# A change to a kernel

A Trainium2 kernel in raw Bass. Each change is traced through the code before it is run; then its result is given, and at the end why.

## The inputs

From the reference program:

~~~python
kernel_name = 'mk_adaln_d1_jaxref_r4_f2e7a4'
~~~

The reference program's inputs, by name, type and shape:

~~~text
L0_attn_x: float32 [2, 2048, 256]
L0_attn_Wq: float32 [256, 256]
L0_attn_Wk: float32 [256, 256]
L0_attn_Wv: float32 [256, 256]
L0_attn_Wm1: float32 [64, 256]
L0_attn_bm1: float32 [64]
L0_attn_Wm2: float32 [16, 64]
L0_attn_bm2: float32 [16]
L0_attn_Wproj: float32 [256, 256]
L0_attn_Wfc: float32 [1024, 256]
L0_attn_Wcp: float32 [256, 1024]
L0_ffn_enc_w: float32 [256, 512]
L0_ffn_enc_b: float32 [512]
L0_ffn_s2c_w: float32 [512, 64]
L0_ffn_s2c_b: float32 [64]
L0_ffn_r_w1: float32 [64, 64]
L0_ffn_r_b1: float32 [64]
L0_ffn_r_w2: float32 [64, 8]
L0_ffn_r_b2: float32 [8]
L0_ffn_e_w1: float32 [8, 64, 256]
L0_ffn_e_b1: float32 [8, 256]
L0_ffn_e_w2: float32 [8, 256, 64]
L0_ffn_e_b2: float32 [8, 64]
L0_ffn_c2s_w: float32 [64, 512]
L0_ffn_c2s_b: float32 [512]
L0_ffn_dec_w: float32 [512, 256]
L0_ffn_dec_b: float32 [256]
L0_ffn_ln_g: float32 [256]
L0_ffn_ln_b: float32 [256]
L0_c: float32 [2, 256]
L0_wmod: float32 [256, 1536]
~~~

## The kernel

This version passes the check below. Parts that the changes do not touch are left out, as marked.

~~~python
import numpy as np
import concourse.bass as bass
from concourse import mybir
from contextlib import ExitStack
BATCH, SEQ, C = 2, 2048, 256
HEADS, HD = 16, 16
HID = 64
FF = 1024
ENC = 512
MOE = 64
NE = 8
EH = 256
P = 128
BLK = 512
NBLK = BATCH * SEQ // BLK
NT = BLK // P
CH = 32
NC = BLK // CH
CT = P // CH
LN_EPS = 1e-5
RMS_EPS = float(np.finfo(np.float32).eps)
WEIGHTS = [
    ("wq", 128, 2 * C), ("wkv", 128, 2 * 2 * C), ("wm1", 128, 2 * HID), ("wm2", 65, HEADS),
    ("wproj", 128, 2 * C), ("wfc", 128, 2 * FF), ("wcp", 128, 8 * C), ("enc", 128, 2 * ENC),
    ("s2c", 128, 4 * MOE), ("rw1", 64, 64), ("rw2", 65, NE), ("ew1", 65, NE * EH),
    ("ew2", 128, 2 * NE * MOE), ("eb2", 8, MOE), ("c2s", 64, ENC), ("dec", 128, 4 * C), ("decb", 1, C),
    ("bm1", 64, 1), ("bm2", 16, 1), ("encb", 128, 4), ("s2cb", 64, 1), ("rb1", 64, 1), ("c2sb", 128, 4),
]
CONSTS = [
    ("ident", 128, 128), ("headblk", 128, 128), ("later", 128, 128), ("eye32", 128, CH), ("pair", 128, 2),
    ("selP", 16, 2 * 128), ("tie", 128, NE * NE), ("inchunk", 16, BLK),
    ("neghalf", 128, NT), ("chunk", 128, CT), ("ones", 1, 128),
]
SETUP = [("wmod", 128, 2 * 6 * C), ("lng", 128, C), ("lnb", 128, C), ("cT", 128, 2 * BATCH)]
def offsets(table):
    out, at = {}, 0
    for name, parts, cols in table:
        out[name] = (at, parts, cols)
        at += cols
    return out, at
WOFF, WCOLS = offsets(WEIGHTS)
COFF, CCOLS = offsets(CONSTS)
SOFF, SCOLS = offsets(SETUP)
G_PE = ["xT0", "xT1", "m1", "q0", "q1", "kv0", "kv1", "kv2", "kv3", "zf", "zt", "kT0", "kT1", "P0", "P1",
        "dk0", "dk1", "dk2", "dk3", "scores", "U0", "U1", "Y0", "Y1", "Y2", "Y3",
        "proj0", "proj1", "y2a", "y2b"]
G_ACT = ["hT0", "hT1", "m1s", "q0", "q1", "gf", "gt", "kT0", "kT1", "Ae0", "Ae1", "Ae2", "Ae3", "yT0", "yT1",
         "y2T0", "y2T1", "sq"]
G_DVE = ["stats", "mv", "xn", "kv0", "kv1", "kv2", "kv3", "df", "dt", "d0", "d1", "P", "pend", "qP",
         "D0", "D1", "D2", "D3", "A0", "A1", "A2", "A3"] \
    + [f"S{c}" for c in range(2 * NC)] + ["y2a", "y2b"]
G_POOL = ["var", "rstd", "Qx", "B0", "B1", "B2", "B3", "G0", "G1", "G2", "G3", "Ks0", "Ks1", "Ks2", "Ks3",
          "Vx0", "Sm0", "Sm1", "Sm2", "Vx1", "Sm3", "Vx2", "Vx3"]
F_PE = [f"fc{m}" for m in range(8)] + [f"cp{i}" for i in range(4)] + ["hT0", "hT1"] \
    + [f"enc{m}" for m in range(4)] + ["s2c", "r1", "contK", "r2", "cT"] \
    + ["sp0"] + [s for e in range(NE) for s in ([f"sp{e + 1}"] if e < NE - 1 else []) + [f"e1_{2 * e}", f"e1_{2 * e + 1}"]
                 + ([f"e2_{e - 1}"] if e else [])] \
    + [f"e2_{NE - 1}"] + [f"c2s{m}" for m in range(4)] + [f"dec{i}" for i in range(4)]
F_ACT = [f"relu{m}" for m in range(8)] + ["hT0", "hT1"] + [f"enc{m}" for m in range(4)] \
    + ["cont", "rh", "contK", "w1", "cT"] + [f"eh{m}" for m in range(16)] + ["mT"] + [f"ra{m}" for m in range(4)] \
    + [f"dec{i}" for i in range(4)]
F_DVE = ["ms", "r2"] + [f"sq{m}" for m in range(8)] + [f"t{i}" for i in range(4)] \
    + ["tg", "x1", "stats", "mv", "xn", "L", "gt", "eq", "eqm", "rank4", "rank", "top1", "top2", "l1", "l2m", "l2", "diff",
       "w2", "c1", "c2", "comb"] + [f"ce{e}" for e in range(NE)] + ["stats3", "mv3", "dn", "g3", "out"]
F_POOL = ["var", "rstd", "x1b"] + [f"cs{e}" for e in range(NE)] + ["var3", "rstd3"]
def done(steps, n, name):
    return n * len(steps) + steps.index(name) + 1
def build(nc, x, w_d, c_d, s_d, out):
    f32 = mybir.dt.float32
    ALU, ACT, AX = mybir.AluOpType, mybir.ActivationFunctionType, mybir.AxisListType
    ctx = ExitStack()
    with ctx:
        def sb(name, shape):
            return ctx.enter_context(nc.sbuf_tensor(name, shape, f32))
        def sem(name):
            return ctx.enter_context(nc.semaphore(name))
        W = sb("W", [P, WCOLS])
        K = sb("K", [P, CCOLS])
        def w(name):
            at, parts, cols = WOFF[name]
            return W[0:parts, at:at + cols]
        def k(name):
            at, parts, cols = COFF[name]
            return K[0:parts, at:at + cols]
# ... lines 85 to 87 left out
        wproj = w("wproj").rearrange("p (k m) -> p k m", k=2)
        wfc = w("wfc").rearrange("p (k m) -> p k m", k=2)
        wcp = w("wcp").rearrange("p (k m) -> p k m", k=8)
# ... lines 91 to 95 left out
        ident = k("ident")
# ... lines 97 to 104 left out
        rstd = sb("rstd", [P, NT])
        m1s = sb("m1s", [65, BLK])
        qs = sb("qs", [P, 2, BLK])
        Qx = sb("Qx", [P, 2, 2, BLK])
        kv = sb("kv", [P, NT, 2 * C])
# ... lines 110 to 112 left out
        gf = sb("gf", [16, BLK])
# ... lines 114 to 116 left out
        gt = sb("gt", [P, NT, HEADS])
        dt = sb("dt", [P, NT, HEADS])
        pend = sb("pend", [P, 2, NC])
        BA = sb("BA", [P, NT, HEADS, CH])
        D = sb("D", [P, NT, HEADS, CH])
        S = sb("S", [P, NC, 2, P])
        carry = [sb(f"carry{b}", [P, 2, P]) for b in range(BATCH)]
        Vx = sb("Vx", [P, 2, 8 * (P + HD)])
        vx_diag = Vx[:, :, :].rearrange("p a (h m) -> p a h m", h=8)[:, :, :, 0:HD]
        Aexp = [sb(f"Aexp{i}", [P, HEADS, P]) for i in range(2)]
        y2T = sb("y2T", [P, 2, BLK])
        y2 = sb("y2", [P, NT, C])
        Ks = y2
        sumsq = sb("sumsq", [P, NT])
        ms = sb("ms", [P, NT])
        r2 = sb("r2", [P, NT])
        R = sb("R", [P, 8, BLK])
# ... lines 134 to 139 left out
        cont = sb("cont", [65, BLK])
        rh = sb("rh", [65, BLK])
        L = sb("L", [P, NT, NE])
# ... lines 143 to 146 left out
        sc = sb("sc", [P, 6, NT])
        lm = sb("lm", [P, NT, NE])
        comb = sb("comb", [P, NT, NE])
        cT = R[0:NE, 3, :]
        ce = h2T
        contK = R[:, 0, 0:NT * (MOE + 1)].rearrange("p (i m) -> p i m", i=NT)
        cs = [R[:, 1 + a, 0:NT * (MOE + 1)].rearrange("p (i m) -> p i m", i=NT) for a in range(2)]
        mT = rh[0:MOE, :]
        dec = xn2
        res = x1
        pg_all = ctx.enter_context(nc.psum_tensor("pg", [P, 4, BLK], f32))
        pg = [pg_all[:, i, :] for i in range(4)]
        pf = [ctx.enter_context(nc.psum_tensor(f"pf{i}", [P, BLK], f32)) for i in range(4)]
        loaded = sem("loaded")
        mod_loaded = sem("mod_loaded")
        x_loaded = [sem(f"x_loaded{i}") for i in range(2)]
        stored = sem("stored")
        zeroed = sem("zeroed")
        setup_act, setup_dve, setup_pe = sem("setup_act"), sem("setup_dve"), sem("setup_pe")
        g_pe, g_act, g_dve, g_pool = sem("g_pe"), sem("g_act"), sem("g_dve"), sem("g_pool")
        f_pe, f_act, f_dve, f_pool = sem("f_pe"), sem("f_act"), sem("f_dve"), sem("f_pool")
        SETUP_DVE = 30
# ... lines 169 to 173 left out
        cTs = s_all[:, 0:4]
        silu = s_all[:, 4:8]
        silu_bc = BA[:, 0, :, :].rearrange("p a b -> p (a b)").rearrange("p (k b m) -> p k b m", k=2, b=2)
        ORDER = ["G0", "F1", "G1", "F2", "F3", "G2", "F4", "G3", "F5", "G5", "F6", "G6", "F7", "G7", "F8", "G8", "G9",
                 "F9", "X0", "G10", "X1", "G10b", "X2", "G11", "X3", "X4", "G13", "X5", "X6", "G14", "X7", "X8",
                 "F20", "F21"]
        def steps(eng, emit):
            def step(ng, nf, pg_, pf_):
                for part in ORDER:
                    if part[0] == "G" and ng is not None:
                        emit(part, ng, pg_)
                    if part[0] != "G" and nf is not None:
                        emit(part, nf, pf_)
            step(0, None, 0, None)
            step(1, 0, 1, 0)
            with eng.Fori(0, NBLK // 2 - 1) as j:
                step(j * 2 + 2, j * 2 + 1, 0, 1)
                step(j * 2 + 3, j * 2 + 2, 1, 0)
            step(None, NBLK - 1, None, 1)
        carried = [0]
        def carry_wait(eng):
            if eng is nc.tensor:
                nc.tensor.ldweights(K[:, 0:64].bitcast(mybir.dt.bfloat16), tile_position=(0, 0))
            elif eng is nc.vector:
                nc.vector.memset(idle[:, 0:1], 0.0)
            else:
                carried[0] = carried[0] % 15 + 1
                nc.gpsimd.tensor_tensor(idle[:, carried[0]:carried[0] + 1], K[:, 0:1], K[:, 0:1], ALU.add)
        def first(n):
            return isinstance(n, int) and n == 0
        def x_count(n, b):
            return (n // 2 + 1) * 16 if isinstance(n, int) else (n - b) * 8 + 16
        block = ctx.enter_context(nc.Block())
        @block.sync
        def _(sp):
            xv = x.rearrange("b (t i p) c -> b t p i c", p=P, i=NT)
            ov = out.rearrange("b (t i p) c -> b t p i c", p=P, i=NT)
            def load_x(t, b):
                sp.dma_start(xin[b][:, :, :], xv[b, t, :, :, :]).then_inc(x_loaded[b], 16)
            def store(n, t, b):
                sp.wait_ge(f_dve, done(F_DVE, n, "out"))
                sp.dma_start(ov[b, t, :, :, :], res[:, :, :]).then_inc(stored, 16)
            sp.dma_start(s_all[:, 0:4], s_d[:, SOFF["cT"][0]:SOFF["cT"][0] + 4]).then_inc(mod_loaded, 16)
            sp.dma_start(wm_v, s_d[:, 0:12 * C]).then_inc(mod_loaded, 16)
            sp.dma_start(S[:, 12:14, :, :].rearrange("p a b c -> p (a b c)"), s_d[:, 12 * C:14 * C]).then_inc(mod_loaded, 16)
            load_x(0, 0)
            sp.dma_start(K[:, :], c_d).then_inc(loaded, 16)
            cut = WOFF["wfc"][0]
            sp.dma_start(W[:, 0:cut], w_d[:, 0:cut]).then_inc(loaded, 16)
            sp.dma_start(W[:, cut:WCOLS], w_d[:, cut:WCOLS]).then_inc(loaded, 16)
            load_x(0, 1)
            with sp.Fori(0, SEQ // BLK - 1) as t:
                for b in range(BATCH):
# ... lines 227 to 233 left out
        def _(pe):
            mm = nc.tensor.matmul
            def tr(out_, in_):
                return nc.tensor.transpose(out_, in_, ident[0:in_.shape[0], 0:in_.shape[0]])
# ... lines 238 to 247 left out
                        last = mm(pg[1 + b][:, a * C:(a + 1) * C], silu_bc[:, kk, b, :],
                                  wmod[:, kk, which * C:(which + 1) * C], start=(kk == 0), stop=(kk == 1))
            last.then_inc(setup_pe, 1)
            pe.wait_ge(loaded, 48)
            pe.wait_ge(setup_dve, SETUP_DVE)
            def before(n, sem_, table, name):
                if not first(n):
                    pe.wait_ge(sem_, done(table, n - 1, name))
            def emit(part, n, b):
# ... lines 257 to 319 left out
                if part in ("G8", "G9"):
                    u = int(part == "G9")
                    pe.wait_ge(g_pool, done(G_POOL, n, f"Ks{2 * u + 1}"))
                    pe.wait_ge(g_dve, done(G_DVE, n, f"S{NC - 1}" if u else "A3"))
                    for ii in range(2):
                        i = 2 * u + ii
                        for h in range(2):
                            for c in range(CT):
                                rows = slice(c * CH, (c + 1) * CH)
                                last = mm(pg[c][:, ii * C + h * P:ii * C + (h + 1) * P], Ks[rows, i, h * P:(h + 1) * P],
                                          kv[rows, i, C + h * P:C + (h + 1) * P], start=True, stop=True)
                    last.then_inc(g_pe, 1)
                if part in ("G10", "G11"):
                    u = int(part == "G11")
                    if u == 0:
                        pe.wait_ge(g_dve, done(G_DVE, n, f"S{2 * NC - 1}"))
                    for i in (2 * u, 2 * u + 1):
                        pe.wait_ge(g_pool, done(G_POOL, n, f"Vx{i}" if i else "Sm0"))
                        pe.wait_ge(g_act, done(G_ACT, n, f"Ae{i}"))
                        for h in range(2):
                            for c in range(CT):
                                t0 = i * P + c * CH
                                mm(pg[h][:, t0:t0 + CH], S[:, i * CT + c, h, :], qs[:, h, t0:t0 + CH],
                                   start=(c == 0), stop=False, skip_group_check=True)
                            for a in range(8 * h, 8 * h + 8):
                                last = mm(pg[h][:, i * P:(i + 1) * P], Vx[:, h, (a % 8) * P:(a % 8 + 1) * P], Aexp[i % 2][:, a, :],
                                          start=False, stop=(a == 8 * h + 7), skip_group_check=True)
                        last.then_inc(g_pe, 1)
                if part == "G13":
                    pe.wait_ge(g_act, done(G_ACT, n, "yT1"))
                    for h in range(2):
# ... lines 351 to 361 left out
                            last.then_inc(g_pe, 1)
                if part in ("F1", "F2"):
                    if part == "F1":
                        pe.wait_ge(g_act, done(G_ACT, n, "y2T1"))
                        before(n, f_act, F_ACT, "dec3")
                    for m in (range(4) if part == "F1" else range(4, 8)):
                        if m >= 4:
# ... lines 369 to 404 left out
                if part == "F8":
                    pe.wait_ge(f_act, done(F_ACT, n, "rh"))
                    for i in range(NT):
                        last = mm(pf[2][:, i * 65:(i + 1) * 65], cont[:, i * P:(i + 1) * P], ident[0:65, 0:65],
                                  is_transpose=True)
                    last.then_inc(f_pe, 1)
                    for i in range(NT):
                        last = mm(pf[0][:, i * NE:(i + 1) * NE], rh[:, i * P:(i + 1) * P], w("rw2"),
                                  start=True, stop=True)
                    last.then_inc(f_pe, 1)
                if part == "F9":
                    pe.wait_ge(f_dve, done(F_DVE, n, "comb"))
                    for i in range(NT):
                        last = tr(pf[1][0:NE, i * P:(i + 1) * P], comb[:, i, :])
                    last.then_inc(f_pe, 1)
                    pe.wait_ge(f_act, done(F_ACT, n, "cT"))
                def scaled(e):
                    if e:
                        pe.wait_ge(f_dve, done(F_DVE, n, f"ce{e - 1}"))
                    pe.wait_ge(f_pool, done(F_POOL, n, f"cs{e}"))
                    for i in range(NT):
                        last = tr(pf[0][0:MOE + 1, i * P:(i + 1) * P], cs[e % 2][:, i, :])
                    last.then_inc(f_pe, 1)
                def second(e):
                    for m in range(2):
                        pe.wait_ge(f_act, done(F_ACT, n, f"eh{2 * e + m}"))
                        last = mm(pf[3][0:MOE, :], we2[:, m, e, :], R[:, 4 + (2 * e + m) % 4, :],
                                  start=(e == 0 and m == 0), stop=False)
                    return last
                if part[0] == "X":
                    e = int(part[1:])
                    if e == 0:
                        scaled(0)
                    if e < NE - 1:
                        scaled(e + 1)
                    if e < NE:
                        pe.wait_ge(f_dve, done(F_DVE, n, f"ce{e}"))
                        for m in range(2):
# ... lines 443 to 467 left out
        def _(act):
            A = nc.scalar.activation
            act.wait_ge(mod_loaded, 48)
            A(silu, cTs, ACT.Sigmoid).then_inc(setup_act, 1)
            act.wait_ge(loaded, 48)
            act.wait_ge(setup_dve, SETUP_DVE)
            def before(n, sem_, table, name):
                if not first(n):
                    act.wait_ge(sem_, done(table, n - 1, name))
            def emit(part, n, b):
                if part == "G1":
                    before(n, g_pe, G_PE, "proj1")
                    before(n, g_act, G_ACT, "sq")
# ... lines 481 to 490 left out
                if part == "G3":
# ... lines 492 to 495 left out
                    for h, bank in ((0, 3), (1, 0)):
                        act.wait_ge(g_pe, done(G_PE, n, f"kT{h}"))
                        A(kT[:, h, :], pg[bank][:, :], ACT.Copy).then_inc(g_act, 1)
                if part in ("G7", "G8", "G10b"):
                    for i in {"G7": [0], "G8": [1], "G10b": [2, 3]}[part]:
                        act.wait_ge(g_dve, done(G_DVE, n, f"A{i}"))
                        if i >= 2:
                            act.wait_ge(g_pe, done(G_PE, n, f"Y{i - 2}"))
                        else:
                            before(n, g_pe, G_PE, f"Y{i + 2}")
                        for c in range(CT):
                            last = A(Aexp[i % 2][:, :, c * CH:(c + 1) * CH], BA[:, i, :, :], ACT.Copy,
                                     scale=k("chunk")[:, c:c + 1])
                        last.then_inc(g_act, 1)
                if part == "G11":
                    act.wait_ge(g_pe, done(G_PE, n, "Y3"))
                    for h in range(2):
                        A(hT[:, h, :], pg[h][:, :], ACT.Copy).then_inc(g_act, 1)
# ... lines 514 to 525 left out
                    last.then_inc(g_act, 1)
                if part in ("F1", "F2"):
                    if part == "F1":
                        before(n, f_pe, F_PE, "dec3")
                    for m in (range(4) if part == "F1" else range(4, 8)):
                        act.wait_ge(f_pe, done(F_PE, n, f"fc{m}"))
                        A(R[:, m, :], pf[m % 4][:, :], ACT.Relu).then_inc(f_act, 1)
# ... lines 533 to 545 left out
                    act.wait_ge(f_pe, done(F_PE, n, "r1"))
                    A(rh[0:64, :], pf[3][0:64, :], ACT.Relu, bias=w("rb1")).then_inc(f_act, 1)
                if part == "F8":
                    act.wait_ge(f_pe, done(F_PE, n, "contK"))
                    A(contK[:, :, :].rearrange("p i m -> p (i m)"), pf[2][:, 0:NT * 65], ACT.Copy).then_inc(f_act, 1)
                    act.wait_ge(f_dve, done(F_DVE, n, "diff"))
                    A(sc[:, 3, :], sc[:, 2, :], ACT.Sigmoid).then_inc(f_act, 1)
                if part == "F9":
                    act.wait_ge(f_pe, done(F_PE, n, "cT"))
                    A(cT, pf[1][0:NE, :], ACT.Copy).then_inc(f_act, 1)
                if part[0] == "X" and int(part[1:]) < NE:
                    e = int(part[1:])
                    for m in (2 * e, 2 * e + 1):
# ... lines 559 to 575 left out
        def _(dve):
            V = nc.vector
            made = [0]
            def setup(ins):
                made[0] += 1
                ins.then_inc(setup_dve, 1)
                dve.wait_ge(setup_dve, made[0])
# ... lines 583 to 598 left out
                    setup(V.scalar_tensor_tensor(dst[:, :], sgn, -1.0, mag, ALU.add, ALU.mult))
                setup(V.tensor_tensor(gscale[b][:, :], gshift[b][:, :], lng, ALU.mult))
                setup(V.tensor_tensor(gshift[b][:, :], gshift[b][:, :], lnb, ALU.mult))
            for t_ in (m1s, cont, rh):
                V.memset(t_[64:65, :], 1.0)
            V.memset(carry[0][:, :, :].rearrange("p a b -> p (a b)"), 0.0)
            setup(V.memset(carry[1][:, :, :].rearrange("p a b -> p (a b)"), 0.0))
            assert made[0] == SETUP_DVE
            dve.wait_ge(loaded, 48)
            def before(n, sem_, table, name):
                if not first(n):
                    dve.wait_ge(sem_, done(table, n - 1, name))
            def mine(table, n, name):
                dve.wait_ge(g_dve if table is G_DVE else f_dve, done(table, n, name))
            def emit(part, n, b):
# ... lines 614 to 669 left out
                if part in ("G8", "G9"):
# ... lines 671 to 674 left out
                    for c in range(NC // 2 * u, NC // 2 * (u + 1)):
                        ii, cc = (c // CT) % 2, c % CT
                        for h in range(2):
                            if c:
                                mine(G_DVE, n, f"S{2 * (c - 1) + h}")
                            src = S[:, c, h, :] if c else carry[b][:, h, :]
                            dst = S[:, c + 1, h, :] if c < NC - 1 else carry[b][:, h, :]
                            V.scalar_tensor_tensor(dst, src, pend[:, h, c:c + 1], pg[cc][:, ii * C + h * P:ii * C + (h + 1) * P],
                                                   ALU.mult, ALU.add).then_inc(g_dve, 1)
                if part == "G14":
                    for a in range(2):
# ... lines 686 to 722 left out
                if part == "F8":
# ... lines 724 to 751 left out
                    V.tensor_tensor(comb[:, :, :], top[:, 1, :, :], sc[:, 4, :].unsqueeze(2).to_broadcast([P, NT, NE]), ALU.mult).then_inc(f_dve, 1)
                    mine(F_DVE, n, "c2")
                    V.tensor_tensor(comb[:, :, :], comb[:, :, :], lm[:, :, :], ALU.add).then_inc(f_dve, 1)
                if part[0] == "X":
                    e = int(part[1:])
                    for ee in ([0, 1] if e == 0 else [e + 1] if e < NE - 1 else []):
                        dve.wait_ge(f_pe, done(F_PE, n, f"sp{ee}"))
                        if ee >= 2:
                            dve.wait_ge(f_pe, done(F_PE, n, f"e1_{2 * (ee - 2) + 1}"))
                        V.tensor_copy(ce[0:65, ee % 2, :], pf[0][0:65, :]).then_inc(f_dve, 1)
                if part == "F21":
                    for i in range(NT):
                        dve.wait_ge(f_act, done(F_ACT, n, f"dec{i}"))
# ... lines 765 to 783 left out
        def _(pool):
            G = nc.gpsimd
            G.memset(Vx[:, :, :].rearrange("p a b -> p (a b)"), 0.0).then_inc(zeroed, 1)
            pool.wait_ge(zeroed, 1)
            pool.wait_ge(loaded, 48)
            pool.wait_ge(setup_dve, SETUP_DVE)
            def before(n, sem_, table, name):
                if not first(n):
                    pool.wait_ge(sem_, done(table, n - 1, name))
            def rsqrt(mv_, out_, eps, table, sem_, n, a):
                G.tensor_scalar(out_[:, :], mv_[:, :, 1], eps, None, ALU.add).then_inc(sem_, 1)
                pool.wait_ge(sem_, done(table, n, a))
                G.tensor_tensor(out_[:, :], out_[:, :], k("neghalf"), ALU.pow).then_inc(sem_, 1)
            def spread_v(n, i):
                if i:
                    pool.wait_ge(g_pe, done(G_PE, n, f"Y{i - 1}"))
                else:
                    before(n, g_pe, G_PE, "Y3")
                carry_wait(nc.gpsimd)
                G.tensor_scalar(vx_diag, kv[:, i, C:2 * C].rearrange("p (a h d) -> p a h d", a=2, h=8), 1.0, 0.0,
                                ALU.mult, ALU.add).then_inc(g_pool, 1)
            def emit(part, n, b):
# ... lines 806 to 832 left out
                def keep_blocks(i):
                    blk = k("headblk").unsqueeze(1)
                    lo = i * CT
                    if i == 0:
                        lo = 1
                        G.tensor_tensor(S[:, 0, :, :], carry[b][:, :, :], blk.to_broadcast([P, 2, P]), ALU.mult)
                    pool.wait_ge(g_dve, done(G_DVE, n, f"S{2 * CT * i + 2 * CT - 1}"))
                    hi = (i + 1) * CT
                    v = S[:, lo:hi, :, :].rearrange("p c h m -> p (c h) m")
                    G.tensor_tensor(v, v, blk.to_broadcast([P, 2 * (hi - lo), P]), ALU.mult).then_inc(g_pool, 1)
                if part == "G7":
                    spread_v(n, 0)
                if part == "G9":
                    keep_blocks(0)
                    keep_blocks(1)
                if part == "G10":
                    keep_blocks(2)
                    spread_v(n, 1)
                    keep_blocks(3)
                if part == "G10b":
                    spread_v(n, 2)
                if part == "G11":
                    spread_v(n, 3)
                if part == "F3":
                    pool.wait_ge(f_dve, done(F_DVE, n, "mv"))
# ... lines 858 to 860 left out
                    pool.wait_ge(f_dve, done(F_DVE, n, "xn"))
                    G.tensor_tensor(x1[:, :, :], x1[:, :, :], gshift[b][:, :].unsqueeze(1).to_broadcast([P, NT, C]),
                                    ALU.add).then_inc(f_pool, 1)
                if part[0] == "X":
                    e = int(part[1:])
                    for ee in ([0, 1] if e == 0 else [e + 1] if e < NE - 1 else []):
                        if ee == 0:
                            pool.wait_ge(f_act, done(F_ACT, n, "contK"))
                            pool.wait_ge(f_dve, done(F_DVE, n, "comb"))
                        if ee >= 2:
                            pool.wait_ge(f_pe, done(F_PE, n, f"sp{ee - 2}"))
                        G.tensor_tensor(cs[ee % 2][:, :, :], contK[:, :, :],
                                        comb[:, :, ee:ee + 1].to_broadcast([P, NT, MOE + 1]), ALU.mult).then_inc(f_pool, 1)
                if part == "F21":
                    pool.wait_ge(f_dve, done(F_DVE, n, "mv3"))
                    carry_wait(nc.gpsimd)
                    rsqrt(mv2, rstd2, LN_EPS, F_POOL, f_pool, n, "var3")
            steps(pool, emit)
def pack(table, offs, cols, arrays):
    out = np.zeros((P, cols), np.float32)
    for name, parts, n in table:
        out[0:parts, offs[name][0]:offs[name][0] + n] = arrays[name].reshape(parts, n)
    return out
def kernel(**inputs):
# ... lines 885 to 888 left out
    ff = {n[len("L0_ffn_"):]: v for n, v in a.items() if n.startswith("L0_ffn_")}
    def rows(m, k=P):
        m = np.ascontiguousarray(m)
        return m.reshape(-1, k, m.shape[-1]).transpose(1, 0, 2)
    def under(m, bias):
        return np.concatenate([m, bias[..., None, :]], axis=-2)
    weights = {
        "wq": rows(at["Wq"].T), "wkv": rows(np.concatenate([at["Wk"].T, at["Wv"].T], axis=1)), "wm1": rows(at["Wm1"].T),
        "wm2": under(at["Wm2"].T, at["bm2"]), "wproj": rows(at["Wproj"].T), "wfc": rows(at["Wfc"].T),
        "wcp": rows(at["Wcp"].T), "enc": rows(ff["enc_w"]), "s2c": rows(ff["s2c_w"]), "rw1": ff["r_w1"],
        "rw2": under(ff["r_w2"], ff["r_b2"]), "ew1": under(ff["e_w1"], ff["e_b1"]).transpose(1, 0, 2),
        "ew2": ff["e_w2"].reshape(NE, 2, P, MOE).transpose(2, 1, 0, 3), "eb2": ff["e_b2"], "c2s": ff["c2s_w"],
        "dec": rows(ff["dec_w"]), "decb": ff["dec_b"], "bm1": at["bm1"], "bm2": at["bm2"],
        "encb": ff["enc_b"].reshape(4, P).T, "s2cb": ff["s2c_b"], "rb1": ff["r_b1"], "c2sb": ff["c2s_b"].reshape(4, P).T,
    }
# ... lines 904 to 908 left out
        "tie": np.broadcast_to(np.arange(NE)[None, :] < np.arange(NE)[:, None], (P, NE, NE)),
        "inchunk": np.broadcast_to(np.arange(BLK) % CH != 0, (16, BLK)), "neghalf": np.full((P, NT), -0.5),
        "chunk": p // CH == np.arange(CT)[None, :], "ones": np.ones((1, P)),
    }
    consts = {n: np.asarray(v, np.float32) for n, v in consts.items()}
    setup = {
        "wmod": rows(a["L0_wmod"]), "lng": np.broadcast_to(ff["ln_g"], (P, C)), "lnb": np.broadcast_to(ff["ln_b"], (P, C)),
# ... lines 916 to 920 left out
    args = [nc.dram_tensor(n, v.shape, mybir.dt.float32, kind="ExternalInput").ap() for n, v in arrays.items()]
    out = nc.dram_tensor("out", (BATCH, SEQ, C), mybir.dt.float32, kind="ExternalOutput").ap()
# ... lines 923 to 926 left out
~~~

## The check

Each version is built for the chip and then run in the instruction-level simulator with its race detector on. The run must end, and the outputs must be finite and agree with the reference within bounds. A version can fail by a data race, a semaphore race, a deadlock, NaN or inf, wrong values, a read of memory that it has not written, or a refusal by the build. The simulator fills memory that was never written with NaN and refuses most reads of bytes that still belong to an earlier tile. The race detector takes semaphore waits and drains, with what follows from them, as order. Queue order serves between TensorE's matmuls and transposes, except in the row-tile case below; on another engine it does not order a compute instruction's write after an earlier compute instruction's read, whatever the distance. It also counts as data races, when nothing orders them, two engines on one PSUM bank and 32-partition quadrant, reads included; two matmuls from different row tiles of one tiling mode into one bank and quadrant; and two Pool instructions in which different Q7 cores both read or both write the same 16 partitions, the cores being counted from each operand's start partition. A wait on an engine's compute instruction covers its earlier compute instructions. Most reads of SBUF or PSUM bytes last written under another tensor's name are refused, padding included.

## Change 1, to the kernel above

~~~diff
--- before.py
+++ after.py
@@ -21,15 +21,15 @@
 RMS_EPS = float(np.finfo(np.float32).eps)
 WEIGHTS = [
     ("wq", 128, 2 * C), ("wkv", 128, 2 * 2 * C), ("wm1", 128, 2 * HID), ("wm2", 65, HEADS),
-    ("wproj", 128, 2 * C), ("wfc", 128, 2 * FF), ("wcp", 128, 8 * C), ("enc", 128, 2 * ENC),
+    ("wproj", 128, 2 * C), ("bm1", 64, 1), ("bm2", 16, 1), ("wfc", 128, 2 * FF), ("wcp", 128, 8 * C), ("enc", 128, 2 * ENC),
     ("s2c", 128, 4 * MOE), ("rw1", 64, 64), ("rw2", 65, NE), ("ew1", 65, NE * EH),
-    ("ew2", 128, 2 * NE * MOE), ("eb2", 8, MOE), ("c2s", 64, ENC), ("dec", 128, 4 * C), ("decb", 1, C),
-    ("bm1", 64, 1), ("bm2", 16, 1), ("encb", 128, 4), ("s2cb", 64, 1), ("rb1", 64, 1), ("c2sb", 128, 4),
+    ("ew2", 128, 2 * NE * MOE), ("eb2", 16, MOE), ("c2s", 64, ENC), ("dec", 128, 4 * C), ("decb", 1, C),
+    ("encb", 128, 4), ("s2cb", 64, 1), ("rb1", 64, 1), ("c2sb", 128, 4),
 ]
 CONSTS = [
     ("ident", 128, 128), ("headblk", 128, 128), ("later", 128, 128), ("eye32", 128, CH), ("pair", 128, 2),
     ("selP", 16, 2 * 128), ("tie", 128, NE * NE), ("inchunk", 16, BLK),
-    ("neghalf", 128, NT), ("chunk", 128, CT), ("ones", 1, 128),
+    ("neghalf", 128, NT), ("chunk", 128, CT), ("ones", 1, 128), ("expert", 16, NE),
 ]
 SETUP = [("wmod", 128, 2 * 6 * C), ("lng", 128, C), ("lnb", 128, C), ("cT", 128, 2 * BATCH)]
 def offsets(table):
@@ -44,29 +44,29 @@
 G_PE = ["xT0", "xT1", "m1", "q0", "q1", "kv0", "kv1", "kv2", "kv3", "zf", "zt", "kT0", "kT1", "P0", "P1",
         "dk0", "dk1", "dk2", "dk3", "scores", "U0", "U1", "Y0", "Y1", "Y2", "Y3",
         "proj0", "proj1", "y2a", "y2b"]
-G_ACT = ["hT0", "hT1", "m1s", "q0", "q1", "gf", "gt", "kT0", "kT1", "Ae0", "Ae1", "Ae2", "Ae3", "yT0", "yT1",
+G_ACT = ["hT0", "hT1", "m1s", "q0", "q1", "gf", "gt", "kT0", "kT1", "Vm0", "Vm1", "Ae0", "Vm2", "Vm3", "Ae1", "Ae2", "Ae3", "yT0", "yT1",
          "y2T0", "y2T1", "sq"]
 G_DVE = ["stats", "mv", "xn", "kv0", "kv1", "kv2", "kv3", "df", "dt", "d0", "d1", "P", "pend", "qP",
          "D0", "D1", "D2", "D3", "A0", "A1", "A2", "A3"] \
     + [f"S{c}" for c in range(2 * NC)] + ["y2a", "y2b"]
 G_POOL = ["var", "rstd", "Qx", "B0", "B1", "B2", "B3", "G0", "G1", "G2", "G3", "Ks0", "Ks1", "Ks2", "Ks3",
-          "Vx0", "Sm0", "Sm1", "Sm2", "Vx1", "Sm3", "Vx2", "Vx3"]
+          "Vx0", "Sm0", "Vx1", "Sm1", "Vx2", "Sm2", "Sm3", "Vx3"]
 F_PE = [f"fc{m}" for m in range(8)] + [f"cp{i}" for i in range(4)] + ["hT0", "hT1"] \
-    + [f"enc{m}" for m in range(4)] + ["s2c", "r1", "contK", "r2", "cT"] \
+    + [f"enc{m}" for m in range(4)] + ["s2c", "r1", "r2", "cT"] \
     + ["sp0"] + [s for e in range(NE) for s in ([f"sp{e + 1}"] if e < NE - 1 else []) + [f"e1_{2 * e}", f"e1_{2 * e + 1}"]
                  + ([f"e2_{e - 1}"] if e else [])] \
     + [f"e2_{NE - 1}"] + [f"c2s{m}" for m in range(4)] + [f"dec{i}" for i in range(4)]
 F_ACT = [f"relu{m}" for m in range(8)] + ["hT0", "hT1"] + [f"enc{m}" for m in range(4)] \
-    + ["cont", "rh", "contK", "w1", "cT"] + [f"eh{m}" for m in range(16)] + ["mT"] + [f"ra{m}" for m in range(4)] \
+    + ["cont", "rh", "w1", "cT"] + [f"eh{m}" for m in range(16)] + ["mT"] + [f"ra{m}" for m in range(4)] \
     + [f"dec{i}" for i in range(4)]
 F_DVE = ["ms", "r2"] + [f"sq{m}" for m in range(8)] + [f"t{i}" for i in range(4)] \
     + ["tg", "x1", "stats", "mv", "xn", "L", "gt", "eq", "eqm", "rank4", "rank", "top1", "top2", "l1", "l2m", "l2", "diff",
-       "w2", "c1", "c2", "comb"] + [f"ce{e}" for e in range(NE)] + ["stats3", "mv3", "dn", "g3", "out"]
-F_POOL = ["var", "rstd", "x1b"] + [f"cs{e}" for e in range(NE)] + ["var3", "rstd3"]
+       "w2", "c1", "c2", "comb", "chi", "clo"] + [f"ce{e}" for e in range(NE)] + ["stats3", "mv3", "dn", "g3", "out"]
+F_POOL = ["var", "rstd", "x1b", "var3", "rstd3"]
 def done(steps, n, name):
     return n * len(steps) + steps.index(name) + 1
 def build(nc, x, w_d, c_d, s_d, out):
-    f32 = mybir.dt.float32
+    f32, f32r = mybir.dt.float32, mybir.dt.float32r
     ALU, ACT, AX = mybir.AluOpType, mybir.ActivationFunctionType, mybir.AxisListType
     ctx = ExitStack()
     with ctx:
@@ -123,7 +123,8 @@
         carry = [sb(f"carry{b}", [P, 2, P]) for b in range(BATCH)]
         Vx = sb("Vx", [P, 2, 8 * (P + HD)])
         vx_diag = Vx[:, :, :].rearrange("p a (h m) -> p a h m", h=8)[:, :, :, 0:HD]
-        Aexp = [sb(f"Aexp{i}", [P, HEADS, P]) for i in range(2)]
+        Aexp = sb("Aexp", [P, HEADS, P])
+        Vm = [sb(f"Vm{i}", [P, CT, C]) for i in range(2)]
         y2T = sb("y2T", [P, 2, BLK])
         y2 = sb("y2", [P, NT, C])
         Ks = y2
@@ -147,17 +148,18 @@
         sc = sb("sc", [P, 6, NT])
         lm = sb("lm", [P, NT, NE])
         comb = sb("comb", [P, NT, NE])
-        cT = R[0:NE, 3, :]
+        parts16 = sb("parts16", [P, NT, 2, NE])
+        sel16 = sb("sel16", [16, NE])
+        cTr = sb("cTr", [16, BLK])
+        cT = cTr[:, :]
         ce = h2T
-        contK = R[:, 0, 0:NT * (MOE + 1)].rearrange("p (i m) -> p i m", i=NT)
-        cs = [R[:, 1 + a, 0:NT * (MOE + 1)].rearrange("p (i m) -> p i m", i=NT) for a in range(2)]
         mT = rh[0:MOE, :]
         dec = xn2
         res = x1
         pg_all = ctx.enter_context(nc.psum_tensor("pg", [P, 4, BLK], f32))
         pg = [pg_all[:, i, :] for i in range(4)]
         pf = [ctx.enter_context(nc.psum_tensor(f"pf{i}", [P, BLK], f32)) for i in range(4)]
-        loaded = sem("loaded")
+        const_loaded, gla_loaded, ffn_loaded = sem("const_loaded"), sem("gla_loaded"), sem("ffn_loaded")
         mod_loaded = sem("mod_loaded")
         x_loaded = [sem(f"x_loaded{i}") for i in range(2)]
         stored = sem("stored")
@@ -174,9 +176,9 @@
         cTs = s_all[:, 0:4]
         silu = s_all[:, 4:8]
         silu_bc = BA[:, 0, :, :].rearrange("p a b -> p (a b)").rearrange("p (k b m) -> p k b m", k=2, b=2)
-        ORDER = ["G0", "F1", "G1", "F2", "F3", "G2", "F4", "G3", "F5", "G5", "F6", "G6", "F7", "G7", "F8", "G8", "G9",
-                 "F9", "X0", "G10", "X1", "G10b", "X2", "G11", "X3", "X4", "G13", "X5", "X6", "G14", "X7", "X8",
-                 "F20", "F21"]
+        ORDER = ["G0", "F1", "G1", "F2", "F3", "G2", "F4", "G3", "F5", "G5", "F6", "G6", "F7", "F8", "G7", "G8",
+                 "F9", "X0", "G9", "X1", "GY0", "X2", "GY1", "X3", "GY2", "X4", "GY3", "X5", "G13", "X6", "G14", "X7",
+                 "X8", "F20", "F21"]
         def steps(eng, emit):
             def step(ng, nf, pg_, pf_):
                 for part in ORDER:
@@ -217,10 +219,10 @@
             sp.dma_start(wm_v, s_d[:, 0:12 * C]).then_inc(mod_loaded, 16)
             sp.dma_start(S[:, 12:14, :, :].rearrange("p a b c -> p (a b c)"), s_d[:, 12 * C:14 * C]).then_inc(mod_loaded, 16)
             load_x(0, 0)
-            sp.dma_start(K[:, :], c_d).then_inc(loaded, 16)
+            sp.dma_start(K[:, :], c_d).then_inc(const_loaded, 16)
             cut = WOFF["wfc"][0]
-            sp.dma_start(W[:, 0:cut], w_d[:, 0:cut]).then_inc(loaded, 16)
-            sp.dma_start(W[:, cut:WCOLS], w_d[:, cut:WCOLS]).then_inc(loaded, 16)
+            sp.dma_start(W[:, 0:cut], w_d[:, 0:cut]).then_inc(gla_loaded, 16)
+            sp.dma_start(W[:, cut:WCOLS], w_d[:, cut:WCOLS]).then_inc(ffn_loaded, 16)
             load_x(0, 1)
             with sp.Fori(0, SEQ // BLK - 1) as t:
                 for b in range(BATCH):
@@ -248,7 +250,8 @@
                         last = mm(pg[1 + b][:, a * C:(a + 1) * C], silu_bc[:, kk, b, :],
                                   wmod[:, kk, which * C:(which + 1) * C], start=(kk == 0), stop=(kk == 1))
             last.then_inc(setup_pe, 1)
-            pe.wait_ge(loaded, 48)
+            pe.wait_ge(const_loaded, 16)
+            pe.wait_ge(gla_loaded, 16)
             pe.wait_ge(setup_dve, SETUP_DVE)
             def before(n, sem_, table, name):
                 if not first(n):
@@ -323,28 +326,26 @@
                     pe.wait_ge(g_dve, done(G_DVE, n, f"S{NC - 1}" if u else "A3"))
                     for ii in range(2):
                         i = 2 * u + ii
+                        pe.wait_ge(g_act, done(G_ACT, n, f"Vm{i}"))
                         for h in range(2):
-                            for c in range(CT):
-                                rows = slice(c * CH, (c + 1) * CH)
-                                last = mm(pg[c][:, ii * C + h * P:ii * C + (h + 1) * P], Ks[rows, i, h * P:(h + 1) * P],
-                                          kv[rows, i, C + h * P:C + (h + 1) * P], start=True, stop=True)
+                            last = mm(pg[2 * ii + h][:, :], Ks[:, i, h * P:(h + 1) * P], Vm[ii][:, :, h * P:(h + 1) * P],
+                                      start=True, stop=True)
                     last.then_inc(g_pe, 1)
-                if part in ("G10", "G11"):
-                    u = int(part == "G11")
-                    if u == 0:
+                if part[0:2] == "GY":
+                    i = int(part[2])
+                    if i == 0:
                         pe.wait_ge(g_dve, done(G_DVE, n, f"S{2 * NC - 1}"))
-                    for i in (2 * u, 2 * u + 1):
-                        pe.wait_ge(g_pool, done(G_POOL, n, f"Vx{i}" if i else "Sm0"))
-                        pe.wait_ge(g_act, done(G_ACT, n, f"Ae{i}"))
-                        for h in range(2):
-                            for c in range(CT):
-                                t0 = i * P + c * CH
-                                mm(pg[h][:, t0:t0 + CH], S[:, i * CT + c, h, :], qs[:, h, t0:t0 + CH],
-                                   start=(c == 0), stop=False, skip_group_check=True)
-                            for a in range(8 * h, 8 * h + 8):
-                                last = mm(pg[h][:, i * P:(i + 1) * P], Vx[:, h, (a % 8) * P:(a % 8 + 1) * P], Aexp[i % 2][:, a, :],
-                                          start=False, stop=(a == 8 * h + 7), skip_group_check=True)
-                        last.then_inc(g_pe, 1)
+                    pe.wait_ge(g_pool, done(G_POOL, n, ("Sm0", "Sm1", "Sm2", "Vx3")[i]))
+                    pe.wait_ge(g_act, done(G_ACT, n, f"Ae{i}"))
+                    for h in range(2):
+                        for c in range(CT):
+                            t0 = i * P + c * CH
+                            mm(pg[h][:, t0:t0 + CH], S[:, i * CT + c, h, :], qs[:, h, t0:t0 + CH],
+                               start=(c == 0), stop=False, skip_group_check=True)
+                        for a in range(8 * h, 8 * h + 8):
+                            last = mm(pg[h][:, i * P:(i + 1) * P], Vx[:, h, (a % 8) * P:(a % 8 + 1) * P], Aexp[:, a, :],
+                                      start=False, stop=(a == 8 * h + 7), skip_group_check=True)
+                    last.then_inc(g_pe, 1)
                 if part == "G13":
                     pe.wait_ge(g_act, done(G_ACT, n, "yT1"))
                     for h in range(2):
@@ -362,6 +363,8 @@
                             last.then_inc(g_pe, 1)
                 if part in ("F1", "F2"):
                     if part == "F1":
+                        if first(n):
+                            pe.wait_ge(ffn_loaded, 16)
                         pe.wait_ge(g_act, done(G_ACT, n, "y2T1"))
                         before(n, f_act, F_ACT, "dec3")
                     for m in (range(4) if part == "F1" else range(4, 8)):
@@ -405,26 +408,20 @@
                 if part == "F8":
                     pe.wait_ge(f_act, done(F_ACT, n, "rh"))
                     for i in range(NT):
-                        last = mm(pf[2][:, i * 65:(i + 1) * 65], cont[:, i * P:(i + 1) * P], ident[0:65, 0:65],
-                                  is_transpose=True)
-                    last.then_inc(f_pe, 1)
-                    for i in range(NT):
                         last = mm(pf[0][:, i * NE:(i + 1) * NE], rh[:, i * P:(i + 1) * P], w("rw2"),
                                   start=True, stop=True)
                     last.then_inc(f_pe, 1)
                 if part == "F9":
-                    pe.wait_ge(f_dve, done(F_DVE, n, "comb"))
-                    for i in range(NT):
-                        last = tr(pf[1][0:NE, i * P:(i + 1) * P], comb[:, i, :])
+                    pe.wait_ge(f_dve, done(F_DVE, n, "clo"))
+                    for i in range(NT):
+                        last = tr(pf[1][0:2 * NE, i * P:(i + 1) * P], parts16[:, i, :, :].rearrange("p a e -> p (a e)"))
                     last.then_inc(f_pe, 1)
                     pe.wait_ge(f_act, done(F_ACT, n, "cT"))
-                def scaled(e):
+                def spread(e):
                     if e:
                         pe.wait_ge(f_dve, done(F_DVE, n, f"ce{e - 1}"))
-                    pe.wait_ge(f_pool, done(F_POOL, n, f"cs{e}"))
-                    for i in range(NT):
-                        last = tr(pf[0][0:MOE + 1, i * P:(i + 1) * P], cs[e % 2][:, i, :])
-                    last.then_inc(f_pe, 1)
+                    mm(pf[0][:, :], sel16[:, e:e + 1].to_broadcast([16, P]).bitcast(f32r), cT.bitcast(f32r),
+                       start=True, stop=True).then_inc(f_pe, 1)
                 def second(e):
                     for m in range(2):
                         pe.wait_ge(f_act, done(F_ACT, n, f"eh{2 * e + m}"))
@@ -434,9 +431,9 @@
                 if part[0] == "X":
                     e = int(part[1:])
                     if e == 0:
-                        scaled(0)
+                        spread(0)
                     if e < NE - 1:
-                        scaled(e + 1)
+                        spread(e + 1)
                     if e < NE:
                         pe.wait_ge(f_dve, done(F_DVE, n, f"ce{e}"))
                         for m in range(2):
@@ -469,11 +466,21 @@
             A = nc.scalar.activation
             act.wait_ge(mod_loaded, 48)
             A(silu, cTs, ACT.Sigmoid).then_inc(setup_act, 1)
-            act.wait_ge(loaded, 48)
+            act.wait_ge(const_loaded, 16)
+            act.wait_ge(gla_loaded, 16)
             act.wait_ge(setup_dve, SETUP_DVE)
             def before(n, sem_, table, name):
                 if not first(n):
                     act.wait_ge(sem_, done(table, n - 1, name))
+            def mask_v(n, i):
+                for c in range(CT):
+                    last = A(Vm[i % 2][:, c, :], kv[:, i, C:2 * C], ACT.Copy, scale=k("chunk")[:, c:c + 1])
+                last.then_inc(g_act, 1)
+            def expand(n, i):
+                act.wait_ge(g_dve, done(G_DVE, n, f"A{i}"))
+                for c in range(CT):
+                    last = A(Aexp[:, :, c * CH:(c + 1) * CH], BA[:, i, :, :], ACT.Copy, scale=k("chunk")[:, c:c + 1])
+                last.then_inc(g_act, 1)
             def emit(part, n, b):
                 if part == "G1":
                     before(n, g_pe, G_PE, "proj1")
@@ -496,18 +503,20 @@
                     for h, bank in ((0, 3), (1, 0)):
                         act.wait_ge(g_pe, done(G_PE, n, f"kT{h}"))
                         A(kT[:, h, :], pg[bank][:, :], ACT.Copy).then_inc(g_act, 1)
-                if part in ("G7", "G8", "G10b"):
-                    for i in {"G7": [0], "G8": [1], "G10b": [2, 3]}[part]:
-                        act.wait_ge(g_dve, done(G_DVE, n, f"A{i}"))
-                        if i >= 2:
-                            act.wait_ge(g_pe, done(G_PE, n, f"Y{i - 2}"))
-                        else:
-                            before(n, g_pe, G_PE, f"Y{i + 2}")
-                        for c in range(CT):
-                            last = A(Aexp[i % 2][:, :, c * CH:(c + 1) * CH], BA[:, i, :, :], ACT.Copy,
-                                     scale=k("chunk")[:, c:c + 1])
-                        last.then_inc(g_act, 1)
-                if part == "G11":
+                    act.wait_ge(g_dve, done(G_DVE, n, "kv3"))
+                    before(n, g_pe, G_PE, "U1")
+                    mask_v(n, 0)
+                    mask_v(n, 1)
+                if part == "G8":
+                    before(n, g_pe, G_PE, "Y3")
+                    expand(n, 0)
+                    act.wait_ge(g_pe, done(G_PE, n, "U0"))
+                    mask_v(n, 2)
+                    mask_v(n, 3)
+                if part in ("GY0", "GY1", "GY2"):
+                    act.wait_ge(g_pe, done(G_PE, n, f"Y{part[2]}"))
+                    expand(n, int(part[2]) + 1)
+                if part == "GY3":
                     act.wait_ge(g_pe, done(G_PE, n, "Y3"))
                     for h in range(2):
                         A(hT[:, h, :], pg[h][:, :], ACT.Copy).then_inc(g_act, 1)
@@ -526,6 +535,8 @@
                     last.then_inc(g_act, 1)
                 if part in ("F1", "F2"):
                     if part == "F1":
+                        if first(n):
+                            act.wait_ge(ffn_loaded, 16)
                         before(n, f_pe, F_PE, "dec3")
                     for m in (range(4) if part == "F1" else range(4, 8)):
                         act.wait_ge(f_pe, done(F_PE, n, f"fc{m}"))
@@ -546,13 +557,11 @@
                     act.wait_ge(f_pe, done(F_PE, n, "r1"))
                     A(rh[0:64, :], pf[3][0:64, :], ACT.Relu, bias=w("rb1")).then_inc(f_act, 1)
                 if part == "F8":
-                    act.wait_ge(f_pe, done(F_PE, n, "contK"))
-                    A(contK[:, :, :].rearrange("p i m -> p (i m)"), pf[2][:, 0:NT * 65], ACT.Copy).then_inc(f_act, 1)
                     act.wait_ge(f_dve, done(F_DVE, n, "diff"))
                     A(sc[:, 3, :], sc[:, 2, :], ACT.Sigmoid).then_inc(f_act, 1)
                 if part == "F9":
                     act.wait_ge(f_pe, done(F_PE, n, "cT"))
-                    A(cT, pf[1][0:NE, :], ACT.Copy).then_inc(f_act, 1)
+                    A(cT.bitcast(f32r), pf[1][0:2 * NE, :], ACT.Copy).then_inc(f_act, 1)
                 if part[0] == "X" and int(part[1:]) < NE:
                     e = int(part[1:])
                     for m in (2 * e, 2 * e + 1):
@@ -599,12 +608,13 @@
                     setup(V.scalar_tensor_tensor(dst[:, :], sgn, -1.0, mag, ALU.add, ALU.mult))
                 setup(V.tensor_tensor(gscale[b][:, :], gshift[b][:, :], lng, ALU.mult))
                 setup(V.tensor_tensor(gshift[b][:, :], gshift[b][:, :], lnb, ALU.mult))
+            dve.wait_ge(const_loaded, 16)
+            V.tensor_copy(sel16[:, :].bitcast(f32r), k("expert"))
             for t_ in (m1s, cont, rh):
                 V.memset(t_[64:65, :], 1.0)
             V.memset(carry[0][:, :, :].rearrange("p a b -> p (a b)"), 0.0)
             setup(V.memset(carry[1][:, :, :].rearrange("p a b -> p (a b)"), 0.0))
             assert made[0] == SETUP_DVE
-            dve.wait_ge(loaded, 48)
             def before(n, sem_, table, name):
                 if not first(n):
                     dve.wait_ge(sem_, done(table, n - 1, name))
@@ -679,7 +689,7 @@
                                 mine(G_DVE, n, f"S{2 * (c - 1) + h}")
                             src = S[:, c, h, :] if c else carry[b][:, h, :]
                             dst = S[:, c + 1, h, :] if c < NC - 1 else carry[b][:, h, :]
-                            V.scalar_tensor_tensor(dst, src, pend[:, h, c:c + 1], pg[cc][:, ii * C + h * P:ii * C + (h + 1) * P],
+                            V.scalar_tensor_tensor(dst, src, pend[:, h, c:c + 1], pg[2 * ii + h][:, cc * P:(cc + 1) * P],
                                                    ALU.mult, ALU.add).then_inc(g_dve, 1)
                 if part == "G14":
                     for a in range(2):
@@ -752,13 +762,17 @@
                     V.tensor_tensor(comb[:, :, :], top[:, 1, :, :], sc[:, 4, :].unsqueeze(2).to_broadcast([P, NT, NE]), ALU.mult).then_inc(f_dve, 1)
                     mine(F_DVE, n, "c2")
                     V.tensor_tensor(comb[:, :, :], comb[:, :, :], lm[:, :, :], ALU.add).then_inc(f_dve, 1)
+                    mine(F_DVE, n, "comb")
+                    V.tensor_copy(parts16[:, :, 0, :].bitcast(f32r), comb[:, :, :]).then_inc(f_dve, 1)
+                    mine(F_DVE, n, "chi")
+                    V.tensor_tensor(parts16[:, :, 1, :].bitcast(f32r), comb[:, :, :], parts16[:, :, 0, :], ALU.subtract).then_inc(f_dve, 1)
                 if part[0] == "X":
                     e = int(part[1:])
                     for ee in ([0, 1] if e == 0 else [e + 1] if e < NE - 1 else []):
                         dve.wait_ge(f_pe, done(F_PE, n, f"sp{ee}"))
                         if ee >= 2:
                             dve.wait_ge(f_pe, done(F_PE, n, f"e1_{2 * (ee - 2) + 1}"))
-                        V.tensor_copy(ce[0:65, ee % 2, :], pf[0][0:65, :]).then_inc(f_dve, 1)
+                        V.tensor_tensor(ce[0:65, ee % 2, :], pf[0][0:65, :], cont[:, :], ALU.mult).then_inc(f_dve, 1)
                 if part == "F21":
                     for i in range(NT):
                         dve.wait_ge(f_act, done(F_ACT, n, f"dec{i}"))
@@ -785,7 +799,7 @@
             G = nc.gpsimd
             G.memset(Vx[:, :, :].rearrange("p a b -> p (a b)"), 0.0).then_inc(zeroed, 1)
             pool.wait_ge(zeroed, 1)
-            pool.wait_ge(loaded, 48)
+            pool.wait_ge(const_loaded, 16)
             pool.wait_ge(setup_dve, SETUP_DVE)
             def before(n, sem_, table, name):
                 if not first(n):
@@ -840,18 +854,18 @@
                     hi = (i + 1) * CT
                     v = S[:, lo:hi, :, :].rearrange("p c h m -> p (c h) m")
                     G.tensor_tensor(v, v, blk.to_broadcast([P, 2 * (hi - lo), P]), ALU.mult).then_inc(g_pool, 1)
-                if part == "G7":
+                if part == "G8":
                     spread_v(n, 0)
                 if part == "G9":
                     keep_blocks(0)
+                if part == "GY0":
+                    spread_v(n, 1)
                     keep_blocks(1)
-                if part == "G10":
+                if part == "GY1":
+                    spread_v(n, 2)
                     keep_blocks(2)
-                    spread_v(n, 1)
                     keep_blocks(3)
-                if part == "G10b":
-                    spread_v(n, 2)
-                if part == "G11":
+                if part == "GY2":
                     spread_v(n, 3)
                 if part == "F3":
                     pool.wait_ge(f_dve, done(F_DVE, n, "mv"))
@@ -861,16 +875,6 @@
                     pool.wait_ge(f_dve, done(F_DVE, n, "xn"))
                     G.tensor_tensor(x1[:, :, :], x1[:, :, :], gshift[b][:, :].unsqueeze(1).to_broadcast([P, NT, C]),
                                     ALU.add).then_inc(f_pool, 1)
-                if part[0] == "X":
-                    e = int(part[1:])
-                    for ee in ([0, 1] if e == 0 else [e + 1] if e < NE - 1 else []):
-                        if ee == 0:
-                            pool.wait_ge(f_act, done(F_ACT, n, "contK"))
-                            pool.wait_ge(f_dve, done(F_DVE, n, "comb"))
-                        if ee >= 2:
-                            pool.wait_ge(f_pe, done(F_PE, n, f"sp{ee - 2}"))
-                        G.tensor_tensor(cs[ee % 2][:, :, :], contK[:, :, :],
-                                        comb[:, :, ee:ee + 1].to_broadcast([P, NT, MOE + 1]), ALU.mult).then_inc(f_pool, 1)
                 if part == "F21":
                     pool.wait_ge(f_dve, done(F_DVE, n, "mv3"))
                     carry_wait(nc.gpsimd)
@@ -897,7 +901,7 @@
         "wm2": under(at["Wm2"].T, at["bm2"]), "wproj": rows(at["Wproj"].T), "wfc": rows(at["Wfc"].T),
         "wcp": rows(at["Wcp"].T), "enc": rows(ff["enc_w"]), "s2c": rows(ff["s2c_w"]), "rw1": ff["r_w1"],
         "rw2": under(ff["r_w2"], ff["r_b2"]), "ew1": under(ff["e_w1"], ff["e_b1"]).transpose(1, 0, 2),
-        "ew2": ff["e_w2"].reshape(NE, 2, P, MOE).transpose(2, 1, 0, 3), "eb2": ff["e_b2"], "c2s": ff["c2s_w"],
+        "ew2": ff["e_w2"].reshape(NE, 2, P, MOE).transpose(2, 1, 0, 3), "eb2": np.concatenate([ff["e_b2"], ff["e_b2"]]), "c2s": ff["c2s_w"],
         "dec": rows(ff["dec_w"]), "decb": ff["dec_b"], "bm1": at["bm1"], "bm2": at["bm2"],
         "encb": ff["enc_b"].reshape(4, P).T, "s2cb": ff["s2c_b"], "rb1": ff["r_b1"], "c2sb": ff["c2s_b"].reshape(4, P).T,
     }
@@ -909,6 +913,7 @@
         "tie": np.broadcast_to(np.arange(NE)[None, :] < np.arange(NE)[:, None], (P, NE, NE)),
         "inchunk": np.broadcast_to(np.arange(BLK) % CH != 0, (16, BLK)), "neghalf": np.full((P, NT), -0.5),
         "chunk": p // CH == np.arange(CT)[None, :], "ones": np.ones((1, P)),
+        "expert": np.arange(16)[:, None] % NE == np.arange(NE)[None, :],
     }
     consts = {n: np.asarray(v, np.float32) for n, v in consts.items()}
     setup = {
~~~

### Trace

1. Hunks in order.
- WEIGHTS moves `bm1`, `bm2` ahead of `wfc`; `eb2` gets 16 rows. CONSTS gains `expert` [16, 8].
- G_ACT gains Vm0..Vm3, G_POOL is reordered, F_PE and F_ACT lose contK, F_DVE gains chi and clo, F_POOL loses cs0..cs7. `f32r` is named.
- `Aexp` becomes one buffer; `Vm[0..1]`, `parts16`, `sel16`, `cTr` are new; `contK` and `cs` go.
- `loaded` splits into three semaphores. ORDER puts F8 before G7 and replaces G10, G10b, G11 by GY0..GY3.
- PE: U by full-K matmuls, one part per Y, ffn wait in F1, router transposes of `parts16`, `spread`.
- ACT: `mask_v`, `expand`, ffn wait, cT written as f32r.
- DVE: `sel16` copy, new U columns, chi/clo, ce as a product.
- Pool: moved `spread_v`/`keep_blocks`, expert block removed. Host: doubled eb2, `expert`.

2. Do the lists match emission? ACT: G3 gives kT0, kT1, Vm0, Vm1; G8 gives Ae0, Vm2, Vm3; GY0..GY2 give Ae1..Ae3; GY3 gives yT0, yT1. That is G_ACT. Pool: G8 Vx0; G9 Sm0; GY0 Vx1, Sm1; GY1 Vx2, Sm2, Sm3; GY2 Vx3. That is G_POOL. F_DVE: comb, chi, clo, then ce0. PE F8 now increments once (r2), then cT. All agree.

3. Are the loads covered? `cut = WOFF["wfc"][0]` now has wq, wkv, wm1, wm2, wproj, bm1, bm2 below it, which is what the named G steps need. PE and ACT wait `gla_loaded`; both wait `ffn_loaded` at F1 when `first(n)`, and the first F part is emitted by `step(1, 0, 1, 0)` with the integer 0. Later trips follow on the same engines. DVE and Pool wait only for K; their printed lines read only `k(...)`. Each semaphore has a single DMA of 16, so no partial count can satisfy a wait.

4. Is `sel16` ready? DVE waits `const_loaded`, copies, then the last `setup(V.memset(carry[1]...))` increments. PE waits `SETUP_DVE`, which covers the earlier copy. The number of setup calls is unchanged, since the copy is outside `setup`.

5. Does U compute the same thing? Vm[ii][row, c, :] is V times chunk(row, c). The matmul over 128 rows gives, at column c*128+m, the sum over rows of chunk c only: the old 32-row product. Output is pg[2*ii+h], 512 fp32, one bank. DVE reads `pg[2 * ii + h][:, cc * P:(cc + 1) * P]`. For c=0, bank h, columns 0..127; c=5 gives ii=1, cc=1, bank 2+h, columns 128..255; c=15 gives ii=1, cc=3. Right. The rhs is [128, 4, 128] against a flat 512 output; element counts agree.

6. Can a Vm slot be overwritten early? Vm0, Vm1 wait `before(U1)`, the last reader of both slots. Vm2, Vm3 wait U0, whose matmuls read both slots. U1 waits Vm2 and Vm3. kv: ACT waits kv3. Next-step kv writes follow later PE matmuls, behind U1, which waited Vm3. Both directions are closed.

7. Single Aexp: expand(0) waits previous Y3; expand(i+1) waits Yi; Yi waits Ae{i}. Its write after read is closed each time. Vx: spread_v(i) waits Y{i-1}, i=0 waits previous Y3. Y1 waits Sm1, which covers Vx1; Y2 waits Sm2 after Vx2; Y3 waits Vx3, after Sm3. Every block of S used is masked: Y1 uses S[4..7], Sm1; Y3 uses S[12..15], Sm3.

8. Does `keep_blocks` race with the scan? Block 0 waits S7, when c=3 has read S[3]. Block 1 waits S15, block 3 waits S31. The `carry[b]` read in block 0 must precede DVE's write at c=15; that wait would be in lines 671 to 674, which are left out. Sm0 keeps its G9 place and sits before the S31 wait of every later Pool block, so a wait on Sm0 would still hold. The omitted text cannot be decided here.

9. Is there a cycle? ORDER is common to all engines. ACT G8 needs U0 from PE G8, which needs Vm1 (G3) and A3. PE G9 needs Vm2/Vm3 and S15, in G8. Y0 needs S31 and Sm0, in G9, and Ae0, in G8. Pool GY0 and ACT GY0 wait Y0, which needs nothing of theirs from GY0. ACT's kv3 wait in G3 stands behind its wait for kT1, and the G_DVE list puts kv3 early, before df. For experts, sp1 waits ce0, DVE gets ce1 from sp1, X1's sp2 waits ce1, ce2 waits sp2 and e1_1. Last: X6 has spread(7) waiting ce6, X7 none. No backward edge among printed waits.

10. Is the new expert product right? comb splits into f32r hi and the f32r-rounded remainder lo; `mine` orders comb, chi, clo. Transposing [128, 16] gives rows 0..7 hi, 8..15 lo. `expert` row r is one where r % 8 == e, so spread gives hi+lo on 128 partitions. Times `cont` including its ones row gives the scaled [65, 512] input, with the bias row scaled too. eb2 concatenated twice has 16 rows to match cT. Producers of both f32r operands write f32r views. The DVE product has one PSUM and one SBUF input; the Trainium skill's PSUM page allows at most one PSUM tensor input.

11. Who orders `cont` for DVE? ce0 waits sp0; PE had waited rh in F8, behind cont. The memset of row 64 is before the DVE setup wait. The next write of cont follows s2c of the next block, after PE waited ce7. cTr is written after the PE cT of that block, behind all earlier readers. parts16 is rewritten by DVE after it waited sp7, behind the transposes. pf[0] is rewritten by spread(0) only after clo, hence after L was read; by spread(e+1) after ce{e}.

12. The removed Pool block also took an indirect edge from x1b to DVE through cs. Does DVE use x1 unordered? `res = x1` is written at F21; normalising there needs rstd3 (Pool), issued after x1b, and a wait on it covers x1b. The exact DVE lines 765 to 783 are omitted. R[:, 0..3] lost writers only. pf[2] lost its contK use; its earlier ACT readers precede rh.

13. Space: Vm adds 8192 bytes per partition and Aexp loses 8192; cTr, parts16, sel16 and `expert` add about 2.3 KiB. The total cannot be formed from printed lines.

14. Weighing: no fault appears in the printed lines. The riskiest new access is the reuse of the single Aexp and the Vm slots, closed by `act.wait_ge(g_pe, done(G_PE, n, f"Y{part[2]}"))` and the U0 wait. Residual risk lies in the omitted carry wait, the x1 ordering and acceptance of the broadcast f32r operand. The forecast is a pass.

Verdict before the run: it passes the check (chance of passing: 80 in 100).

### Result

The version passed the check.

## Why change 1 passed

A near version failed with a semaphore race:

~~~text
SemaphoreRace: DVE (I-3857) waits for semaphore $100 loaded >= 16, which can be met by SP (I-56) (incremented it to 16) and also by SP (I-58) (incremented it to 48): on hardware the wait may pass after either.
~~~

From that version to this one:

~~~diff
--- before.py
+++ after.py
@@ -22,8 +22,8 @@
 WEIGHTS = [
     ("wq", 128, 2 * C), ("wkv", 128, 2 * 2 * C), ("wm1", 128, 2 * HID), ("wm2", 65, HEADS),
-    ("wproj", 128, 2 * C), ("wfc", 128, 2 * FF), ("wcp", 128, 8 * C), ("enc", 128, 2 * ENC),
+    ("wproj", 128, 2 * C), ("bm1", 64, 1), ("bm2", 16, 1), ("wfc", 128, 2 * FF), ("wcp", 128, 8 * C), ("enc", 128, 2 * ENC),
     ("s2c", 128, 4 * MOE), ("rw1", 64, 64), ("rw2", 65, NE), ("ew1", 65, NE * EH),
     ("ew2", 128, 2 * NE * MOE), ("eb2", 16, MOE), ("c2s", 64, ENC), ("dec", 128, 4 * C), ("decb", 1, C),
-    ("bm1", 64, 1), ("bm2", 16, 1), ("encb", 128, 4), ("s2cb", 64, 1), ("rb1", 64, 1), ("c2sb", 128, 4),
+    ("encb", 128, 4), ("s2cb", 64, 1), ("rb1", 64, 1), ("c2sb", 128, 4),
 ]
 CONSTS = [
@@ -160,5 +160,5 @@
         pg = [pg_all[:, i, :] for i in range(4)]
         pf = [ctx.enter_context(nc.psum_tensor(f"pf{i}", [P, BLK], f32)) for i in range(4)]
-        loaded = sem("loaded")
+        const_loaded, gla_loaded, ffn_loaded = sem("const_loaded"), sem("gla_loaded"), sem("ffn_loaded")
         mod_loaded = sem("mod_loaded")
         x_loaded = [sem(f"x_loaded{i}") for i in range(2)]
@@ -220,8 +220,8 @@
             sp.dma_start(S[:, 12:14, :, :].rearrange("p a b c -> p (a b c)"), s_d[:, 12 * C:14 * C]).then_inc(mod_loaded, 16)
             load_x(0, 0)
-            sp.dma_start(K[:, :], c_d).then_inc(loaded, 16)
+            sp.dma_start(K[:, :], c_d).then_inc(const_loaded, 16)
             cut = WOFF["wfc"][0]
-            sp.dma_start(W[:, 0:cut], w_d[:, 0:cut]).then_inc(loaded, 16)
-            sp.dma_start(W[:, cut:WCOLS], w_d[:, cut:WCOLS]).then_inc(loaded, 16)
+            sp.dma_start(W[:, 0:cut], w_d[:, 0:cut]).then_inc(gla_loaded, 16)
+            sp.dma_start(W[:, cut:WCOLS], w_d[:, cut:WCOLS]).then_inc(ffn_loaded, 16)
             load_x(0, 1)
             with sp.Fori(0, SEQ // BLK - 1) as t:
@@ -251,5 +251,6 @@
                                   wmod[:, kk, which * C:(which + 1) * C], start=(kk == 0), stop=(kk == 1))
             last.then_inc(setup_pe, 1)
-            pe.wait_ge(loaded, 48)
+            pe.wait_ge(const_loaded, 16)
+            pe.wait_ge(gla_loaded, 16)
             pe.wait_ge(setup_dve, SETUP_DVE)
             def before(n, sem_, table, name):
@@ -363,4 +364,6 @@
                 if part in ("F1", "F2"):
                     if part == "F1":
+                        if first(n):
+                            pe.wait_ge(ffn_loaded, 16)
                         pe.wait_ge(g_act, done(G_ACT, n, "y2T1"))
                         before(n, f_act, F_ACT, "dec3")
@@ -464,5 +467,6 @@
             act.wait_ge(mod_loaded, 48)
             A(silu, cTs, ACT.Sigmoid).then_inc(setup_act, 1)
-            act.wait_ge(loaded, 48)
+            act.wait_ge(const_loaded, 16)
+            act.wait_ge(gla_loaded, 16)
             act.wait_ge(setup_dve, SETUP_DVE)
             def before(n, sem_, table, name):
@@ -532,4 +536,6 @@
                 if part in ("F1", "F2"):
                     if part == "F1":
+                        if first(n):
+                            act.wait_ge(ffn_loaded, 16)
                         before(n, f_pe, F_PE, "dec3")
                     for m in (range(4) if part == "F1" else range(4, 8)):
@@ -603,5 +609,5 @@
                 setup(V.tensor_tensor(gscale[b][:, :], gshift[b][:, :], lng, ALU.mult))
                 setup(V.tensor_tensor(gshift[b][:, :], gshift[b][:, :], lnb, ALU.mult))
-            dve.wait_ge(loaded, 16)
+            dve.wait_ge(const_loaded, 16)
             V.tensor_copy(sel16[:, :].bitcast(f32r), k("expert"))
             for t_ in (m1s, cont, rh):
@@ -610,5 +616,4 @@
             setup(V.memset(carry[1][:, :, :].rearrange("p a b -> p (a b)"), 0.0))
             assert made[0] == SETUP_DVE
-            dve.wait_ge(loaded, 48)
             def before(n, sem_, table, name):
                 if not first(n):
@@ -795,5 +800,5 @@
             G.memset(Vx[:, :, :].rearrange("p a b -> p (a b)"), 0.0).then_inc(zeroed, 1)
             pool.wait_ge(zeroed, 1)
-            pool.wait_ge(loaded, 48)
+            pool.wait_ge(const_loaded, 16)
             pool.wait_ge(setup_dve, SETUP_DVE)
             def before(n, sem_, table, name):
~~~

The place most easily broken is DVE's early read of K, `V.tensor_copy(sel16[:, :].bitcast(f32r), k("expert"))`, placed before the rest of the loads are needed. The near version guarded it with `dve.wait_ge(loaded, 16)` while three DMAs (K, low W, high W) each added 16 to `loaded`. The message names that wait and says SP I-56 (count 16) and SP I-58 (count 48) can both meet it.

The deciding rule is in the message and in the Trainium skill's DMA page: the 16 engines of a DMA finish independently, so with several DMAs in flight on one semaphore a count of 16 may mix their increments and does not prove K has landed. The original kernel was protected by waiting only for 48, the full sum.

This version gives each DMA its own semaphore: `const_loaded`, `gla_loaded`, `ffn_loaded`. Each reaches 16 only through its own transfer. The cut at `wfc` matters too: `bm1` and `bm2` now lie below it, in the `gla_loaded` part, and PE and ACT wait `ffn_loaded` at the first F1. DVE's wait for 48 could go, since its printed reads use K only. A chip run of either version is not run.

The trace in hindsight. The forecast was right. Step 3 decided it: "Each semaphore has a single DMA of 16, so no partial count can satisfy a wait" is the reason the near version lacks, and it also placed `bm1` and `bm2` below the cut. Step 4 tied `sel16` to `const_loaded`.

Step 12 is false in "R[:, 0..3] lost writers only": Pool's read of `contK` and PE's transposes of `cs` went as well. Step 8 is false in "the S31 wait of every later Pool block": by the index in `keep_blocks`, block 1 waits S15, block 2 waits S23 and only block 3 waits S31. That Sm0 comes before all of these still holds.

Steps 8 and 12 rested on left-out lines, for the carry wait and the x1 ordering, and step 3's claim for DVE and Pool covers printed lines only. The pass settles these for the simulator, with space and the broadcast f32r operand.

To carry over. When a wait for the sum of several DMAs on one semaphore is split into earlier waits, check that each partial wait has a semaphore fed by its own DMA alone, or that every increment it does not count is ordered after the wait or after the increments it counts, and that every operand read after it lies inside that DMA's range.
